# A change to a kernel

A Trainium2 kernel in raw Bass. Each change is traced through the code before it is run; then its result is given, and at the end why.

## The inputs

From the reference program:

~~~python
kernel_name = 'mk_early_fusion_d1_tok_img1024_r4_94a5b7'
~~~

The reference program's inputs, by name, type and shape:

~~~text
x: float32 [64, 3, 96, 96]
txt: float32 [64, 77, 256]
L0_tok_W: float32 [256, 768]
L0_tok_b: float32 [256]
L0_tok_cls_token: float32 [1, 1, 256]
L0_tok_pos_enc: float32 [1, 37, 256]
L0_attn_Wq: float32 [256, 256]
L0_attn_bq: float32 [256]
L0_attn_Wk: float32 [256, 256]
L0_attn_bk: float32 [256]
L0_attn_Wv: float32 [256, 256]
L0_attn_bv: float32 [256]
L0_attn_Wo: float32 [256, 256]
L0_attn_bo: float32 [256]
L0_ffn_gate_w: float32 [8, 256]
L0_ffn_w_gate: float32 [8, 128, 256]
L0_ffn_w_up: float32 [8, 128, 256]
L0_ffn_w_down: float32 [8, 256, 128]
~~~

## The kernel

This version passes the check below. Parts that the changes do not touch are left out, as marked.

~~~python
from contextlib import ExitStack
import numpy as np
import concourse.bass as bass
from concourse import mybir
F32 = mybir.dt.float32
F32R = mybir.dt.float32r
BF16 = mybir.dt.bfloat16
I32 = mybir.dt.int32
U32 = mybir.dt.uint32
ALU = mybir.AluOpType
ACT = mybir.ActivationFunctionType
AX_X = mybir.AxisListType.X
P = 128
IMAGES = 64
PAIRS = IMAGES // 2
PATCHES = 36
CLS_AT = PATCHES
TXT = 77
TOK = PATCHES + 1 + TXT
TOKENS = IMAGES * TOK
D = 256
KC = D // P
# ... lines 23 to 25 left out
DH = D // HEADS
HPC = P // DH
KVW = P + HPC
EXPERTS = 8
INNER = 128
# ... lines 31 to 37 stand in the diff
POS_N, POS_LOW = PATCHES + 3, 64
POS_K = POS_LOW + 48
TILES = (TOKENS + EXPERTS * (P - 1)) // P
NO_TOKEN = 1 << 20
EARLY_PAIRS = 23
# ... lines 43 to 48 left out
CONSTS = {
    "c_ident": (P, P), "c_earlier": (TOK, TOK), "c_mask": (P, KVW), "c_weight8": (TOK, EXPERTS),
# ... lines 51 to 56 left out
KGW = D + EXPERTS
RANK_AT, EARLY_AT = KC * KVW, 320
# ... lines 59 to 62 left out
DROP_W = KGW + D + D
X_RING = 3
class Turn:
# ... lines 66 to 78 left out
    def slot(self, ring):
        return self.c % ring
    def rounds(self, ring, back=0):
        return self.m * (self.unroll // ring) + (self.c - back) // ring + 1
def build(nc, x, txt, w_tok, pos, wq, bq, wkgv, wo, wo_rows, bias, drop, bias_kv, bo_col, wgu_in, wdown_in, ids, consts, slots, out):
    scratch = nc.dram_tensor("sorted_rows", (EXPERTS * REGION + P, ROW), F32, kind="Internal").ap()
    with ExitStack() as ctx:
        def sb(name, shape, dt=F32, at=ctx):
            return at.enter_context(nc.sbuf_tensor(name, shape, dt))
        def parts(name, shape, at=ctx):
# ... lines 89 to 94 left out
        wq_hi, wq_lo = parts("wq", [P, KC, D])
        wkgv_hi, wkgv_lo = parts("wkgv", [P, KC, KGW + D])
        wo_hi, wo_lo = parts("wo", [P, KC, KGW])
        wgu = sb("wgu", [P, EXPERTS, KC, 2 * INNER])
        bq_s = sb("bq_s", [P, KC])
# ... lines 100 to 102 left out
        bias_bf = sb("bias_bf", [P, KGW], BF16)
# ... lines 104 to 112 left out
        con, at = {}, 0
# ... lines 114 to 122 left out
        stats1 = sb("stats1", [TOK, 2, 6])
# ... lines 124 to 129 left out
        xnT_hi, xnT_lo = parts("xnT", [P, 2, KC, QW])
# ... lines 131 to 144 left out
        with ExitStack() as room:
# ... lines 146 to 148 left out
            pos_r = sb("pos_r", [POS_K, SEL_W + D], F32R, room)
            w_tok_hi, w_tok_lo = parts("w_tok", [P, FC, D], room)
            bias_s = sb("bias_s", [BIAS_R, KGW], at=room)
            drop_s = sb("drop_s", [P, DROP_W], at=room)
            bias_kv_s = sb("bias_kv_s", [1, 2 * D], at=room)
# ... lines 154 to 162 stand in the diff
            v_sb = sb("v_sb", [TOK, 2, KC, KVW], at=room)
            kv_sb = sb("kv_sb", [P, 2, KC, KVW], at=room)
            den = sb("den", [TOK, 2, HEADS], at=room)
            z = sb("z", [TOK, 2, HEADS], at=room)
            attn = sb("attn", [TOK, 2, D], at=room)
# ... lines 168 to 179 left out
            first = sb("first", [TOK, 2], at=room)
# ... lines 181 to 193 left out
        sizes = [4 * X_UNIT, FC * D, KC * (KGW + D), KC * D, KC * KGW, KC * D]
# ... lines 195 to 201 left out
        b_att = ps("b_att", [P, 2, 512])
        b_w = ps("b_w", [P, 2, 512])
        b_t = ps("b_t", [P, 512])
        b_x, b_gu = (b_v[:, :], b_t[:, :]), (b_kg[:, 0, :], b_kg[:, 1, :])
        def turn_a_bank(m):
            return (b_w, b_att)[m.slot(2)][:, 0, 0:DUO * P]
        def down_bank(m):
            return (b_w, b_att)[m.slot(2)][:, 1, 0:DUO * D]
        gate_mean, wo_gates, bo_gate = b_v[:, 0:EXPERTS], b_v[:, EXPERTS:3 * EXPERTS], b_v[0:BIAS_R, 3 * EXPERTS:4 * EXPERTS]
        def turn_attn_bank(p):
            return b_t if p < PAIRS - 1 else b_att[:, 0, :]
        def out_banks(p):
            return b_w if p < PAIRS - 1 else b_att
        def rank_bank(p):
            return b_att[0:TOK, int(p == PAIRS - 3), RANK_AT:RANK_AT + 2 * EXPERTS]
        early_held, early_ends = b_att[0:EXPERTS, 0, EARLY_AT:EARLY_AT + 1], b_att[0:1, 0, EARLY_AT:EARLY_AT + ENDS_W]
# ... lines 218 to 223 stand in the diff
        def tiles_of(m):
            return [Turn(0, DUO * m.n + k) for k in range(DUO)]
        s_const = sem("s_const")
        s_tokw = sem("s_tokw")
        s_tokw2 = sem("s_tokw2")
# ... lines 229 to 239 left out
        s_posb = sem("s_posb")
# ... lines 241 to 250 left out
        stats1_done = sem("stats1_done")
        mv1_ready = sem("mv1_ready")
# ... lines 253 to 255 left out
        xnT_hi_ready = sem("xnT_hi_ready")
        xnT_lo_ready = sem("xnT_lo_ready")
        q_done = sem("q_done")
        q_parts = sem("q_parts")
        q_ready = sem("q_ready")
# ... lines 261 to 267 left out
        apply_done = sem("apply_done")
# ... lines 269 to 273 left out
        attnT_lo_ready = sem("attnT_lo_ready")
# ... lines 275 to 287 left out
        logits_ready = sem("logits_ready")
# ... lines 289 to 325 left out
        def straight(steps, step):
            for i in steps:
                step(Turn(0, i))
# ... lines 329 to 335 left out
        def units(eng, unit, order):
            for what in order:
# ... lines 338 to 341 left out
                elif isinstance(what, int):
# ... lines 343 to 345 left out
        def row_pieces(pairs):
            pieces = []
            for image in range(2 * pairs[0], 2 * pairs[-1] + 2):
                first, end = image * PATCHES, (image + 1) * PATCHES
                for t in range(first // P, (end - 1) // P + 1):
                    pieces.append((image, t, max(first, t * P), min(end, (t + 1) * P)))
            return pieces
        def pos_bank(n):
            return (b_w[:, 0, :], b_w[:, 1, :], b_t[:, :], b_v[:, :], b_kg[:, 1, :])[n]
        def patch_bank(t):
            bank = (b_att, b_kg)[(t.c // 2) % 2]
# ... lines 357 to 359 left out
        def _(sp):
# ... lines 361 to 365 left out
            def load_text(n):
                p = Turn(0, n)
                if p.had(2):
                    sp.wait_ge(mv1_ready, p.upto(2))
                sp.dma_start(rows_all[CLS_AT + 1:TOK, 2 * n:2 * n + 2, 0:D],
                             txt[:, 2 * n:2 * n + 2]).then_inc(s_in[p.slot(2)], 16)
            def patch_rows(k):
                for image, t, first, end in row_pieces(ROW_SETS[k]):
                    at = first - image * PATCHES
                    sp.wait_ge(patches_ready, t + 1)
                    sp.dma_start(rows_all[at:at + end - first, image, 0:D],
                                 patch_out[first - t * P:end - t * P, t]).then_inc(patch_in[k], 16)
# ... lines 378 to 380 left out
            def load_down(n):
# ... lines 382 to 384 left out
                half = slice(n * EXPERTS // 2, (n + 1) * EXPERTS // 2)
                sp.dma_start(wdown[:, half], wdown_in.rearrange("p (e d) -> p e d", e=EXPERTS)[:, half]).then_inc(s_down_w, 16)
            def cls_rows(n):
                half = slice(n * IMAGES // 2, (n + 1) * IMAGES // 2)
# ... lines 389 to 402 left out
            sp.dma_start(bq_s[:], bq).then_inc(s_small, 16)
# ... lines 404 to 479 left out
        def _(pool):
            G = nc.gpsimd
            def rstd1_of(p):
                k = p % 8
                pool.wait_ge(s_prep, 1)
                pool.wait_ge(mv1_ready, p + 1)
                if p >= 1:
                    pool.wait_ge(rstd1_step, 5 * p)
                if p >= 8:
                    pool.wait_ge(logits_ready, p - 7)
                G.tensor_scalar(ve1[:, 0, :], mv1[:, p % 2, :, 1], LN_EPS, None, ALU.add).then_inc(rstd1_step, 1)
                G.tensor_scalar(ve1[:, 1, :], mv1[:, p % 2, :, 0], -1.0, None, ALU.mult).then_inc(rstd1_step, 1)
                pool.wait_ge(rstd1_step, 5 * p + 2)
                G.tensor_tensor(rstd1[:, k, :], ve1[:, 0, :], half_neg[0:TOK, :], ALU.pow).then_inc(rstd1_step, 1)
                pool.wait_ge(rstd1_step, 5 * p + 3)
                G.tensor_tensor(shift1[:, k, :], ve1[:, 1, :], rstd1[:, k, :], ALU.mult).then_inc(rstd1_step, 1)
                G.tensor_tensor(spread1[:, k, :], ve1[:, 0, :], rstd1[:, k, :], ALU.mult).then_inc(rstd1_step, 1)
            def rstd2_of(p):
# ... lines 498 to 505 left out
                G.tensor_scalar(ve2[:], mv2[:, k, :, 1], LN_EPS, None, ALU.add).then_inc(rstd2_step, 1)
# ... lines 507 to 519 left out
            def count_chosen(p):
# ... lines 521 to 524 left out
                G.tensor_tensor(so_far[0:TOK, (p + 1) % 2], so_far[0:TOK, p % 2], chosen[:, p % 2],
                                ALU.add).then_inc(so_far_ready, 1)
            def scatter(p):
# ... lines 528 to 530 left out
                G.tensor_scalar(route_w[:], tanh_top[:, p % 2, :], 1.0, 0.5, ALU.add, ALU.mult).then_inc(field_step, 1)
# ... lines 532 to 539 left out
                        out=scratch[0:EXPERTS * REGION, :],
                        out_offset=bass.IndirectOffsetOnAxis(ap=place[:, k, b:b + 1], axis=0),
                        in_=rows[:, k, b, :], in_offset=None).then_inc(scattered[k], 16)
            def step(i):
                if 0 <= i - 3:
# ... lines 545 to 552 stand in the diff
            done = [0]
            def bias_link(ins):
                ins.then_inc(bias_step, 1)
                done[0] += 1
                pool.wait_ge(bias_step, done[0])
            def bias_parts(columns):
                for r, first in enumerate(BIAS_ROWS):
                    below = slice(first, BIAS_R)
                    whole, part = bias_s[below, columns], bias_bf[below, columns]
                    bias_link(G.tensor_copy(part, whole))
                    if r < 2:
                        rest = slice(BIAS_ROWS[r + 1], BIAS_R)
# ... lines 565 to 572 left out
            bias_parts(slice(0, D))
            pool.wait_ge(s_weights, 16 * WEIGHT_DMAS)
            drop_first(wkgv_k[:, :, D:KGW], slice(D, KGW)).then_inc(dropped, 1)
            drop_first(wkgv_k[:, :, 0:D], slice(0, D)).then_inc(dropped, 1)
            drop_first(wkgv_k[:, :, KGW:], slice(KGW, KGW + D)).then_inc(dropped, 1)
            pool.wait_ge(dropped, 2)
            G.tensor_scalar(wkgv_k[0:1, 0, 0:D], bias_kv_s[:, 0:D], 1.0, None, ALU.add).then_inc(dropped, 1)
            pool.wait_ge(dropped, 4)
            G.tensor_copy(wkgv_k[0:1, 0, KGW:], bias_kv_s[:, D:]).then_inc(dropped, 1)
# ... lines 582 to 591 stand in the diff
            count_chosen(PAIRS - 2)
            scatter(PAIRS - 3)
            count_chosen(PAIRS - 1)
            rstd2_of(PAIRS - 2)
            top_value(PAIRS - 2)
# ... lines 597 to 612 left out
        def _(act):
            S = nc.scalar
            def unit(u):
# ... lines 616 to 619 left out
                S.copy(xp_hi[:, u.slot(X_RING)].rearrange("p f n -> p (f n)"), x_in[:, k * X_UNIT:(k + 1) * X_UNIT]).then_inc(x_hi_ready, 1)
            def turned(bank=b_t):
                return bank[:, 0:4 * TOK].rearrange("p (k t) -> p k t", k=KC)
            def attention_high(p):
# ... lines 624 to 626 left out
                S.copy(attnT_hi[:], turned(turn_attn_bank(p))).then_inc(attnT_hi_ready, 1)
            def tanh(p):
# ... lines 629 to 631 left out
                S.activation(tanh_top[:, p % 2, :], top_n[:, p % 2, :], ACT.Tanh, scale=0.5).then_inc(tanh_ready, 1)
            def centred(p):
                act.wait_ge(rstd2_step, 5 * p + 2)
                for b in range(2):
                    last = S.activation(rows[:, p % 4, b, 0:D], rows[:, p % 4, b, 0:D], ACT.Identity,
                                        bias=mean_neg[:, p % 4, b:b + 1])
                last.then_inc(centred_ready, 1)
            def normalised(p):
                act.wait_ge(rstd1_step, 5 * p + 5)
                if p >= 1:
                    act.wait_ge(turn_done, p)
                for b in range(2):
                    last = S.activation(xn[:, b, 1:], rows_all[0:TOK, 2 * p + b, 1:D], ACT.Identity,
                                        bias=shift1[:, p % 8, b:b + 1], scale=rstd1[:, p % 8, b:b + 1])
                last.then_inc(xn_ready, 1)
            def keys(p):
                act.wait_ge(kg_done, p + 1)
                if p >= 4:
                    act.wait_ge(logits_ready, p - 3)
                S.copy(gate_part[:, p % 4], b_kg[0:TOK, :, D:KGW]).then_inc(gate_part_ready, 1)
                if p >= 1:
                    act.wait_ge(k_ready, p)
                S.activation(k_exp[:], b_kg[0:TOK, :, 0:D], ACT.Exp, bias=one_neg[0:TOK, :]).then_inc(kv_parts, 1)
            def values(p):
# ... lines 656 to 658 left out
                S.copy(v_sb[:, :, :, 0:P].rearrange("p b k e -> p (b k) e"),
                       b_v[0:TOK, :].rearrange("p (a e) -> p a e", e=P)).then_inc(v_ready, 1)
            def denominators(p):
                act.wait_ge(apply_done, p + 1)
                if p >= 1:
                    act.wait_ge(z_done, p)
                heads = b_att[0:TOK, :, 0:KC * KVW].rearrange("p b (k w) -> p b k w", k=KC)
                S.activation(den[:].rearrange("p b (k h) -> p b k h", k=KC), heads[:, :, :, P:KVW], ACT.Identity,
# ... lines 667 to 702 stand in the diff
                S.copy(w_tok_hi[:, half].rearrange("p f d -> p (f d)"), w_tok_raw[:, at]).then_inc(w_hi, 1)
            def positions(n):
                act.wait_ge(pos_done, n + 2)
                S.copy(posb[:, 2 * n:2 * n + 2].rearrange("p t d -> p (t d)"), pos_bank(n)).then_inc(posb_ready, 1)
            def positions_last():
                act.wait_ge(pos_done, 1)
                S.copy(posb[:, POS_TILES - 1], pos_bank(4)[:, 0:D]).then_inc(posb_ready, 1)
                S.copy(cls_row[:], pos_bank(4)[0:1, D:2 * D]).then_inc(posb_ready, 1)
            def weight_high(n):
# ... lines 712 to 716 left out
                raw, hi = ((wkgv_raw, wkgv_hi), (wq_raw, wq_hi), (wo_raw, wo_hi))[n]
                S.copy(hi[:].rearrange("p k d -> p (k d)"), raw).then_inc(weight_hi, 1)
            act.wait_ge(bias_step, 1)
            for row in BIAS_ROWS:
                act.dma_start(bias_s[row:row + 1, :], bias).then_inc(s_bias, 16)
# ... lines 722 to 729 left out
            positions(2)
            unit(Turn(0, 3))
            positions(3)
            for n in range(4, PT):
                unit(Turn(0, n))
# ... lines 735 to 740 stand in the diff
            def duo_step(j):
                if (j - 1).within(DUOS):
                    m = j - 1
                    act.wait_ge(turn_a_done, m.upto())
                    if m.had(3):
                        act.wait_ge(down_done, m.upto(3))
                    S.copy(duo(actT, m, 3), turn_a_bank(m).rearrange("p (t n) -> p t n", t=DUO)).then_inc(actT_ready, 1)
                if j.within(DUOS):
                    m = j
                    act.wait_ge(gu_done, m.upto())
                    for t in tiles_of(m):
                        last = S.activation(silu_g[:, t.slot(4)], b_gu[m.slot(2)][:, t.slot(2) * D:t.slot(2) * D + INNER], ACT.Silu,
                                            scale=rows_all[:, t.n, GAIN:GAIN + 1])
                    last.then_inc(silu_ready, 1)
                if (j + 2).within(DUOS):
                    m = j + 2
                    act.wait_ge(turn_x_done, m.upto())
                    S.copy(duo(xsT, m, 3).rearrange("p t k n -> p (t k n)"), b_x[m.slot(2)]).then_inc(xsT_ready, 1)
            attention_high(PAIRS - 2)
            S.activation(silu_ahead[:], bq_s[:, 0:1], ACT.Silu)
# ... lines 761 to 773 left out
        def _(dve):
            V = nc.vector
            def low(to, whole, high):
                return V.tensor_tensor(to, whole, high.bitcast(F32), ALU.subtract)
# ... lines 778 to 783 left out
            V.memset(xn[:, :, 0:1], 1.0)
            V.memset(ones_bf[:], 1.0).then_inc(s_prep, 1)
            def w_tok_part(h):
                half, at = slice(h * FC // 2, (h + 1) * FC // 2), slice(h * FC // 2 * D, (h + 1) * FC // 2 * D)
                dve.wait_ge(w_hi, h + 1)
# ... lines 789 to 798 stand in the diff
                low(pos_r[POS_LOW:, SEL_W:], pos_s[POS_LOW:, SEL_W:], pos_r[POS_LOW:, SEL_W:]).then_inc(pos_split, 1)
            def tables():
                dve.wait_ge(s_const, 16 * CONST_DMAS)
                V.tensor_copy(earlier[:], con["c_earlier"])
                for k in range(2):
                    last = V.tensor_copy(so_far[:, k], con["c_region"].rearrange("p (b e) -> p b e", b=2))
                last.then_inc(s_posb, 1)
            def patches_out(t):
# ... lines 807 to 809 left out
                V.tensor_tensor(patch_out[:, t.n], patch_bank(t), posb[:, t.n % POS_TILES], ALU.add).then_inc(patches_ready, 1)
            def unit(u):
                k = u.slot(4)
                dve.wait_ge(x_hi_ready, u.upto())
                low(xp_lo[:, u.slot(X_RING)].rearrange("p f n -> p (f n)"), x_in[:, k * X_UNIT:(k + 1) * X_UNIT],
# ... lines 815 to 817 left out
            def stats(src, to, mv, done, ready, p):
                for b in range(2):
                    last = V.bn_stats(to[:, b, :], src(b))
                last.then_inc(done, 1)
                dve.wait_ge(done, p + 1)
                for b in range(2):
                    last = V.bn_aggr(mv[:, b, :], to[:, b, :])
                last.then_inc(ready, 1)
            def turned(bank=b_t):
                return bank[:, 0:4 * TOK].rearrange("p (k t) -> p k t", k=KC)
            def stats_1(p):
                for k, pairs in enumerate(ROW_SETS):
                    if p == pairs[0]:
                        dve.wait_ge(patch_in[k], 16 * len(row_pieces(pairs)))
                if p == 0:
                    dve.wait_ge(s_cls_rows, 16)
                if p == PAIRS // 2:
                    dve.wait_ge(s_cls_rows, 32)
# ... lines 836 to 845 stand in the diff
            def masked(p):
                dve.wait_ge(kvm_done, p + 1)
                if p >= 1:
                    dve.wait_ge(apply_done, p)
                V.tensor_tensor(kv_sb[:].rearrange("p b k w -> p (b k) w"),
# ... lines 851 to 861 stand in the diff
                    dve.wait_ge(kvm_done, p)
                V.scalar_tensor_tensor(k_sb[:], k_exp[:], 1.0, b_kg[0:TOK, :, 0:D], ALU.min, ALU.max).then_inc(k_ready, 1)
            def residual(p):
                dve.wait_ge(wo_done, p + 1)
                if p >= 4:
                    dve.wait_ge(scattered[p % 4], 32 * (p // 4))
                V.tensor_tensor(rows[:, p % 4, :, 0:D], out_banks(p)[0:TOK, :, 0:D],
                                rows_all[0:TOK, 2 * p:2 * p + 2, 0:D], ALU.add).then_inc(h2_ready, 1)
            def gate_logits(p):
                dve.wait_ge(wo_done, p + 1)
                dve.wait_ge(gate_part_ready, p + 1)
                for b in range(2):
                    last = V.scalar_tensor_tensor(logits[:, p % 2, b, :], out_banks(p)[0:TOK, b, D:KGW], rstd1[:, p % 8, b:b + 1],
                                                  gate_part[:, p % 4, b, :], ALU.mult, ALU.add)
                last.then_inc(logits_ready, 1)
# ... lines 877 to 881 left out
            def attention(p):
# ... lines 883 to 885 left out
                dve.wait_ge(apply_done, p + 1)
                if p >= 1:
                    dve.wait_ge(turn_attn_done, p)
                heads = b_att[0:TOK, :, 0:KC * KVW].rearrange("p b (k w) -> p b k w", k=KC)
# ... lines 890 to 896 left out
            def route(p):
                dve.wait_ge(logits_ready, p + 1)
# ... lines 899 to 907 left out
                V.tensor_reduce(first[:], ranked[:], AX_X, ALU.max).then_inc(first_ready, 1)
# ... lines 909 to 912 left out
                V.tensor_tensor(chosen[:, p % 2], ranked[:],
                                first[:].rearrange("p (b a) -> p b a", a=1).to_broadcast([TOK, 2, EXPERTS]),
                                ALU.is_equal).then_inc(chosen_ready, 1)
            def places(p):
# ... lines 917 to 923 left out
                for b in range(2):
                    last = V.tensor_tensor_reduce(place_e[:, b, :], rank_bank(p)[:, b * EXPERTS:(b + 1) * EXPERTS],
                                                  chosen[:, p % 2, b, :], 1.0, 0.0, ALU.mult, ALU.add,
# ... lines 927 to 937 left out
            def early_ends_out():
# ... lines 939 to 941 left out
                early_link(V.tensor_scalar(early_f[:, 1:2], early_before, -1.0, float(EARLY_TILES), ALU.mult, ALU.add), 4)
            def over_slots(ap):
                return ap.rearrange("p (a e) -> p a e", a=1).to_broadcast([1, EARLY_TILES, EXPERTS])
            def early_slots():
# ... lines 946 to 948 left out
                V.tensor_reduce(slot_e[:], past[:], AX_X, ALU.add)
                early_link(V.tensor_tensor(past_n[:], past[:], over_slots(ends[:, 0, EXPERTS:2 * EXPERTS]), ALU.mult), 7)
            def early_rows():
                early_link(V.tensor_reduce(slot_s[:], past_n[:], AX_X, ALU.add), 8)
                early_link(V.scalar_tensor_tensor(slot_r[:], slot_s[:], -float(P), slots_s[:, EARLY_TILES * EXPERTS:],
                                                  ALU.mult, ALU.add), 9)
                early_link(V.scalar_tensor_tensor(slot_r2[:], slot_e[:], float(REGION), slot_r[:], ALU.mult, ALU.add), 10)
                V.tensor_copy(slot_row[:, 0:EARLY_TILES], slot_r2[:])
                V.tensor_copy(slot_expert[:, 0:EARLY_TILES], slot_e[:]).then_inc(early_ready, 1)
            def step(i):
                if 0 <= i - 1:
                    masked(i - 1)
                if i == EARLY_PAIRS + 4:
                    early_count()
                if i == EARLY_PAIRS + 5:
                    early_ends_out()
                if 0 <= i - 4:
                    places(i - 4)
                if i == EARLY_PAIRS + 5:
                    early_slots()
                if i == EARLY_PAIRS + 6:
# ... lines 970 to 990 stand in the diff
                dve.wait_ge(gate_pe, 1)
                V.tensor_tensor(gate_c[:], wkgv_k[:, :, D:KGW], gate_mean.rearrange("p (k e) -> p k e", k=1).to_broadcast([P, KC, EXPERTS]),
                                ALU.subtract).then_inc(gate_step, 1)
            def gate_columns():
                dve.wait_ge(gate_pe, 2)
                dve.wait_ge(s_bias, 16 * len(BIAS_ROWS))
                V.tensor_copy(wo_gate, wo_gates.rearrange("p (k e) -> p k e", k=KC)).then_inc(gate_step, 1)
                V.tensor_copy(bias_s[:, D:KGW], bo_gate).then_inc(bo_gate_ready, 1)
            def weight_low(n):
                whole, high, to = ((wkgv_raw, wkgv_hi, wkgv_lo), (wq_raw, wq_hi, wq_lo), (wo_raw, wo_hi, wo_lo))[n]
                dve.wait_ge(weight_hi, n + 1)
                low(to[:].rearrange("p k d -> p (k d)"), whole, high[:].rearrange("p k d -> p (k d)")).then_inc(weight_step, 1)
            def room_setup():
                for n in (PT - 2, PT - 1):
                    patches_out(Turn(0, n))
                dve.wait_ge(patches_ready, PT)
                V.memset(v_sb[:, :, :, P:], 1.0)
# ... lines 1008 to 1015 stand in the diff
                if j.within(DUOS):
                    m = j
                    dve.wait_ge(silu_ready, m.upto())
                    if m.had(2):
                        dve.wait_ge(turn_a_done, m.upto(2))
# ... lines 1021 to 1025 left out
                if (j - 1).within(DUOS):
# ... lines 1027 to 1031 left out
                    for t in tiles_of(m):
                        at = t.slot(2) * D
                        last = V.scalar_tensor_tensor(result[:, t.slot(RESULT_RING)], rows_all[:, t.n, 0:D], rows_all[:, t.n, MEAN:MEAN + 1],
                                                      down_bank(m)[:, at:at + D], ALU.add, ALU.add)
# ... lines 1036 to 1039 left out
            def late_count():
                dve.wait_ge(table_pe, 1)
                V.tensor_copy(tail_at[:], region_ends).then_inc(table_ready, 1)
                table_link(V.tensor_scalar(held_i[:, 0:1], region_end, con["c_regcol"][:, 0:1], float(P - 1), ALU.subtract, ALU.add), 1)
# ... lines 1044 to 1046 left out
            def late_slots():
# ... lines 1048 to 1051 left out
                V.tensor_reduce(slot_e[:], past[:], AX_X, ALU.add)
                table_link(V.tensor_tensor(past_n[:], past[:], over_slots(ends[:, 1, EXPERTS:2 * EXPERTS]), ALU.mult), 7)
            def late_rows():
                table_link(V.tensor_reduce(slot_s[:], past_n[:], AX_X, ALU.add), 8)
                table_link(V.scalar_tensor_tensor(slot_r[:], slot_s[:], -float(P), slots_s[:, EARLY_TILES * EXPERTS:],
                                                  ALU.mult, ALU.add), 9)
                table_link(V.scalar_tensor_tensor(slot_r2[:], slot_e[:], float(REGION), slot_r[:], ALU.mult, ALU.add), 10)
                V.tensor_scalar(slot_row[:, EARLY_TILES:], slot_r2[:], ends[:, 1, 2 * EXPERTS:], float(EXPERTS * REGION),
                                ALU.add, ALU.min)
                V.tensor_scalar(slot_expert[:, EARLY_TILES:], slot_e[:], float(EXPERTS - 1), None, ALU.min).then_inc(table_ready, 1)
# ... lines 1062 to 1068 stand in the diff
            gate_logits(PAIRS - 2)
            places(PAIRS - 3)
            route(PAIRS - 2)
            attention_low(PAIRS - 1)
            stats_2(PAIRS - 2)
# ... lines 1074 to 1086 left out
        def _(pe):
            T = nc.tensor
            def product(to, left, right, start, stop):
                (left_hi, left_lo), (right_hi, right_lo) = left, right
                T.matmul(to, left_hi, right_hi, start=start, stop=False)
                T.matmul(to, left_hi, right_lo, start=False, stop=False)
                return T.matmul(to, left_lo, right_hi, start=False, stop=stop)
            def unit(u):
# ... lines 1095 to 1098 left out
                for f in range(FC):
                    if u.fixed and u.n == 0 and f % (FC // 2) == 0:
                        pe.wait_ge(w_lo, f // (FC // 2) + 1)
                    last = product(patch_bank(u), (xp_hi[:, xk, f, :], xp_lo[:, xk, f, :]),
                                   (w_tok_hi[:, f, :], w_tok_lo[:, f, :]), f == 0, f == FC - 1)
                last.then_inc(unit_done, 1)
            def rank(p):
# ... lines 1106 to 1110 left out
                elif p == PAIRS - 3:
# ... lines 1112 to 1114 left out
                if p == PAIRS - 2:
                    pe.wait_ge(attnT_lo_ready, PAIRS)
                if p == PAIRS - 1:
                    pe.wait_ge(logits_ready, PAIRS)
                ranks = rank_bank(p)
                T.matmul(ranks, earlier[:], chosen[:, p % 2].rearrange("p b e -> p (b e)"), start=True, stop=False)
                T.matmul(ranks[:, EXPERTS:], ones_bf[0:TOK, :], chosen[:, p % 2, 0, :], start=False, stop=False)
                for b in range(2):
                    last = T.matmul(ranks, ones_bf[:, :], so_far[:, p % 2, b:b + 1, :].to_broadcast([P, 2, EXPERTS]),
                                    start=False, stop=(b == 1))
                last.then_inc(rank_done, 1)
            def key_value(p):
# ... lines 1127 to 1131 left out
                    pe.wait_ge(attn_ready, p)
                for b in range(2):
                    for c in range(KC):
                        last = T.matmul(b_att[:, b, c * KVW:(c + 1) * KVW], k_sb[:, b, c * P:(c + 1) * P],
                                        v_sb[:, b, c, :], start=True, stop=True)
# ... lines 1137 to 1143 stand in the diff
                    for b in range(2):
# ... lines 1145 to 1152 stand in the diff
                    pe.wait_ge(gate_part_ready, p)
# ... lines 1154 to 1173 stand in the diff
                    to = out_banks(p)[0:TOK, b, 0:KGW]
                    T.matmul(to, ones_bf[:], bias_bf[:], start=True, stop=False)
                    for c in range(KC):
                        at = slice(b * TOK, (b + 1) * TOK)
                        last = product(to, (attnT_hi[:, c, at], attnT_lo[:, c, at]), (wo_hi[:, c, :], wo_lo[:, c, :]),
                                       False, c == KC - 1)
# ... lines 1180 to 1197 stand in the diff
                    for b in range(2):
# ... lines 1199 to 1214 stand in the diff
                pe.wait_ge(attn_ready, EARLY_PAIRS + 3)
                for b in range(2):
                    last = T.matmul(early_held, so_far[:, EARLY_PAIRS % 2, b, :], ones_bf[:, 0:1], start=(b == 0), stop=(b == 1))
                last.then_inc(early_pe, 1)
            def early_slots():
                pe.wait_ge(early_chain, 3)
                pe.wait_ge(attn_ready, EARLY_PAIRS + 4)
                T.matmul(early_ends, early_f[:, 0:1], con["c_tri"], start=True, stop=True)
                T.matmul(early_before, con["c_before"], early_f[:, 0:1], start=True, stop=True).then_inc(early_pe, 1)
            def step(i):
                if i == EARLY_PAIRS + 4:
                    early_count()
                if i == EARLY_PAIRS + 5:
                    early_slots()
                if 0 <= i - 4:
                    rank(i - 4)
                if 0 <= i - 1:
                    key_value(i - 1)
# ... lines 1233 to 1247 stand in the diff
                pe.wait_ge(posb_ready, 6)
                for k in range(KC):
                    last = T.matmul(gate_mean, average[:], wkgv_k[:, k, D:KGW], start=(k == 0), stop=(k == KC - 1))
                last.then_inc(gate_pe, 1)
            def gate_weights():
                pe.wait_ge(gate_step, 1)
                for c in range(KC):
                    for k in range(KC):
                        at = k * D + c * P
                        T.matmul(wo_gates[:, c * EXPERTS:(c + 1) * EXPERTS], wo_rows_s[:, at:at + P], gate_c[:, k, :],
                                 start=(k == 0), stop=(k == KC - 1))
                for k in range(KC):
                    last = T.matmul(bo_gate, bo_s[:, k, :], gate_c[:, k, :], start=(k == 0), stop=(k == KC - 1))
# ... lines 1261 to 1267 stand in the diff
                return T.matmul(bank[:, at:at + D], pos_r[:, start:start + P], pos_r[:, SEL_W:], start=True, stop=True)
            def positions():
                pe.wait_ge(pos_split, 2)
                position(POS_TILES - 1, pos_bank(4), 0)
                T.matmul(pos_bank(4)[0:1, D:2 * D], pos_r[:, SEL_W - 1:SEL_W], pos_r[:, SEL_W:],
                         start=True, stop=True).then_inc(pos_done, 1)
                for n in range(4):
                    position(2 * n, pos_bank(n), 0)
# ... lines 1276 to 1283 stand in the diff
            for i in range(PAIRS):
                step(i)
            expert_of = [[pe.alloc_register(f"expert{g}_{k}") for k in range(EXPERT_LOAD)] for g in range(2)]
            def load_experts(g):
                if g * EXPERT_LOAD < EARLY_TILES:
# ... lines 1289 to 1294 left out
            def gate_up(m, n):
                t = tiles_of(m)[n]
                e, to = expert(t), b_gu[m.slot(2)][:, n * D:n * D + 2 * INNER]
                for k in range(KC):
                    last = T.matmul(to, xsT[:, t.slot(6), k, :], wgu[:, bass.ds(e, 1), k, :], start=(k == 0), stop=(k == KC - 1))
                return last
            def turn_act(m):
                pe.wait_ge(act_ready, m.upto())
                if m.n == 0:
                    pe.wait_ge(logits_ready, PAIRS - 1)
                if m.n == 1:
                    pe.wait_ge(place_ready, PAIRS)
                for t in tiles_of(m):
                    last = T.transpose(turn_a_bank(m)[:, t.slot(2) * P:(t.slot(2) + 1) * P], act_u[:, t.slot(4)], ident)
                last.then_inc(turn_a_done, 1)
            def turn_rows(m):
                if m.n == 0:
                    pe.wait_ge(v_ready, PAIRS)
                if m.n == 1:
                    pe.wait_ge(attnT_lo_ready, PAIRS - 1)
                pe.wait_ge(row_loaded[m.n % 4], 16 * DUO * (m.n // 4 + 1))
                for t in tiles_of(m):
                    for k in range(KC):
                        at = (t.slot(2) * KC + k) * P
                        last = T.transpose(b_x[m.slot(2)][:, at:at + P], rows_all[:, t.n, k * P:(k + 1) * P], ident)
                last.then_inc(turn_x_done, 1)
            def down(m):
# ... lines 1322 to 1326 left out
                for t in tiles_of(m):
                    e = expert(t)
                    last = T.matmul(down_bank(m)[:, t.slot(2) * D:(t.slot(2) + 1) * D], actT[:, t.slot(6)],
# ... lines 1330 to 1352 left out
            def late_count():
                pe.wait_ge(so_far_ready, PAIRS)
                for b in range(2):
                    T.matmul(region_ends, ones_bf[:, 0:1], so_far[:, PAIRS % 2, b, :], start=(b == 0), stop=(b == 1))
                for b in range(2):
                    last = T.matmul(region_end, so_far[:, PAIRS % 2, b, :], ones_bf[:, 0:1], start=(b == 0), stop=(b == 1))
                last.then_inc(table_pe, 1)
            def late_slots():
                pe.wait_ge(table_step, 4)
                T.matmul(tile_ends, tiles_f[:, 1:2], con["c_tri"], start=True, stop=False)
                T.matmul(tile_ends, early_f[:, 2:3], con["c_gap"], start=False, stop=True).then_inc(table_pe, 1)
# ... lines 1364 to 1401 left out
    packed, at = np.zeros((P, CONST_W), f), 0
# ... lines 1403 to 1420 left out
def biases(bo):
    s = zeros(1, KGW)
    s[0, 0:D] = bo
    return s
def bias_columns(bo):
    s = zeros(P, KC, BIAS_R)
    for row in BIAS_ROWS:
        s[:, :, row] = bo.reshape(KC, P).T
# ... lines 1429 to 1432 left out
    at = np.concatenate([np.arange(1, PATCHES + 1), [0], np.arange(PATCHES + 1, TOK)])
    return (np.arange(IMAGES)[None, :] * TOK + at[:, None]).astype(np.int32)
def kernel(**inputs):
# ... lines 1436 to 1444 left out
    layout = {
        "x": patches.transpose(0, 3, 2, 1).reshape(PT, P, -1),
        "txt": v["txt"].transpose(1, 0, 2),
        "w_tok": chunks(v["tok_W"].T).reshape(P, -1),
        "pos": stacked(_np.concatenate([selectors(), _np.concatenate([
            v["tok_pos_enc"][0, 1:], v["tok_b"][None], v["tok_cls_token"].reshape(1, D), v["tok_pos_enc"][0, 0:1]])], axis=1)),
        "wq": chunks(v["attn_Wq"].T).reshape(P, -1),
        "bq": v["attn_bq"].reshape(KC, P).T,
        "wkgv": chunks(_np.concatenate([v["attn_Wk"].T, v["ffn_gate_w"].T, v["attn_Wv"].T], axis=1)).reshape(P, -1),
        "wo": chunks(_np.concatenate([v["attn_Wo"].T, zeros(D, EXPERTS)], axis=1)).reshape(P, -1),
        "wo_rows": chunks(v["attn_Wo"]).reshape(P, -1),
        "bias": biases(v["attn_bo"]),
# ... lines 1457 to 1476 left out
~~~

## The check

Each version is built for the chip and then run in the instruction-level simulator with its race detector on. The run must end, and the outputs must be finite and agree with the reference within bounds. A version can fail by a data race, a semaphore race, a deadlock, NaN or inf, wrong values, a read of memory that it has not written, or a refusal by the build. The simulator fills memory that was never written with NaN and refuses most reads of bytes that still belong to an earlier tile.

## Change 1, to the kernel above

~~~diff
--- before.py
+++ after.py
@@ -31,7 +31,8 @@
 REGION = TOKENS + P
 ROW = D + 4
 MEAN, GAIN, ID = D, D + 1, D + 2
-QW = 256
+GROUP = 2
+QW = GROUP * 2 * TOK
 PT = IMAGES * PATCHES // P
 POS_TILES = 9
 SEL_W = P + PATCHES + 1
@@ -154,9 +155,9 @@
             bo_s = sb("bo_s", [P, KC, BIAS_R], at=room)
             average = sb("average", [P, P], at=room)
         with ExitStack() as room:
-            q_exp = sb("q_exp", [P, KC, 2 * TOK], at=room)
-            q_relu = sb("q_relu", [P, KC, 2 * TOK], at=room)
-            qT = sb("qT", [P, KC, 2 * TOK], at=room)
+            q_exp = sb("q_exp", [P, QW], at=room)
+            q_relu = sb("q_relu", [P, QW], at=room)
+            qT = sb("qT", [P, 2, KC, QW], at=room)
             k_exp = sb("k_exp", [TOK, 2, D], at=room)
             k_sb = sb("k_sb", [TOK, 2, D], at=room)
             gate_part = sb("gate_part", [TOK, 4, 2, EXPERTS], at=room)
@@ -218,6 +219,9 @@
         early_before = b_att[0:EXPERTS, 0, EARLY_AT + 32:EARLY_AT + 33]
         region_ends, region_end = b_att[0:1, 1, RANK_AT:RANK_AT + EXPERTS], b_att[0:EXPERTS, 1, EARLY_AT:EARLY_AT + 1]
         tile_ends = b_att[0:1, 1, EARLY_AT + 32:EARLY_AT + 32 + ENDS_W]
+        def of_pair(ring, p):
+            first = p % GROUP * 2 * TOK
+            return ring[:, p // GROUP % 2, :, first:first + 2 * TOK]
         def duo(ring, m, rounds=2):
             first = m.slot(rounds) * DUO
             return ring[:, first:first + DUO]
@@ -545,8 +549,8 @@
                     rstd2_of(i - 3)
                 if 0 <= i - 4:
                     scatter(i - 4)
-                if 0 <= i + 2 < PAIRS:
-                    rstd1_of(i + 2)
+                if 0 <= i + 3 < PAIRS:
+                    rstd1_of(i + 3)
                 if 0 <= i - 3:
                     top_value(i - 3)
                     count_chosen(i - 3)
@@ -582,10 +586,11 @@
             drop_first(wq_k, slice(KGW + D, DROP_W)).then_inc(dropped, 1)
             pool.wait_ge(bo_gate_ready, 1)
             bias_parts(slice(D, KGW))
+            step(-3)
             step(-2)
             step(-1)
             pool.wait_ge(s_const, 16 * CONST_DMAS)
-            pool.wait_ge(s_posb, 2)
+            pool.wait_ge(s_posb, 1)
             pool.wait_ge(patches_ready, PT)
             for i in range(PAIRS + 1):
                 step(i)
@@ -667,36 +672,37 @@
                              bias=z_eps[0:TOK, :]).then_inc(den_done, 1)
             def tokens_high(p):
                 act.wait_ge(turn_done, p + 1)
-                if p >= 2:
-                    act.wait_ge(q_done, p - 1)
-                S.copy(xnT_hi[:, p % 2, :, 0:2 * TOK], turned()).then_inc(xnT_hi_ready, 1)
-            def queries(p):
-                act.wait_ge(q_done, p + 1)
-                if p >= 1:
-                    act.wait_ge(q_ready, p)
-                for c in range(KC):
-                    at = b_w[:, c, 0:2 * TOK]
-                    S.activation(q_exp[:, c, :], at, ACT.Exp, bias=bq_s[:, c:c + 1])
-                    last = S.activation(q_relu[:, c, :], at, ACT.Relu, bias=bq_s[:, c:c + 1])
-                last.then_inc(q_parts, 1)
+                if p >= 4:
+                    act.wait_ge(q_done, p - 2)
+                S.copy(of_pair(xnT_hi, p), turned()).then_inc(xnT_hi_ready, 1)
+            def queries(h):
+                c = h % KC
+                act.wait_ge(q_done, h + 1)
+                if h >= 1:
+                    act.wait_ge(q_ready, h)
+                S.activation(q_exp[:], b_w[:, c, 0:QW], ACT.Exp, bias=bq_s[:, c:c + 1])
+                S.activation(q_relu[:], b_w[:, c, 0:QW], ACT.Relu, bias=bq_s[:, c:c + 1]).then_inc(q_parts, 1)
             def step(i):
                 if 0 <= i - 2:
                     attention_high(i - 2)
                 if 0 <= i - 4:
                     tanh(i - 4)
-                if 0 <= i + 1 < PAIRS:
-                    normalised(i + 1)
+                if 0 <= i + 2 < PAIRS:
+                    normalised(i + 2)
                 if 0 <= i:
                     keys(i)
+                if i == 0:
+                    queries(0)
+                if 0 <= i:
                     values(i)
+                if 0 <= i + 2 < PAIRS:
+                    tokens_high(i + 2)
                 if 0 <= i - 3:
                     centred(i - 3)
                 if 0 <= i - 1:
                     denominators(i - 1)
-                if 0 <= i + 1 < PAIRS:
-                    tokens_high(i + 1)
-                if 0 <= i:
-                    queries(i)
+                if 0 <= i < PAIRS - 1:
+                    queries(i + 1)
             def w_tok_part(h, arrived):
                 half, at = slice(h * FC // 2, (h + 1) * FC // 2), slice(h * FC // 2 * D, (h + 1) * FC // 2 * D)
                 act.wait_ge(arrived, 16)
@@ -735,6 +741,7 @@
                 if 12 <= n < 15:
                     weight_high(n - 12)
             act.wait_ge(s_small, 16 * SMALL_DMAS)
+            step(-2)
             step(-1)
             for i in range(PAIRS):
                 step(i)
@@ -789,10 +796,6 @@
                 low(w_tok_lo[:, half].rearrange("p f d -> p (f d)"), w_tok_raw[:, at],
                     w_tok_hi[:, half].rearrange("p f d -> p (f d)")).then_inc(w_lo, 1)
             def position():
-                for k in range(2):
-                    V.memset(xnT_hi[:, k, :, 2 * TOK:].bitcast(F32), 0.0)
-                    last = V.memset(xnT_lo[:, k, :, 2 * TOK:].bitcast(F32), 0.0)
-                last.then_inc(s_posb, 1)
                 dve.wait_ge(s_pos, 16)
                 V.tensor_copy(pos_r[:], pos_s[:]).then_inc(pos_split, 1)
                 dve.wait_ge(pos_split, 1)
@@ -836,10 +839,12 @@
                 dve.wait_ge(s_in[p % 2], 16 * (p // 2 + 1))
                 if p >= 2:
                     dve.wait_ge(rstd1_step, 5 * (p - 1))
+                if 1 <= p <= 3:
+                    dve.wait_ge(mv1_ready, p)
                 stats(lambda b: rows_all[0:TOK, 2 * p + b, 0:D], stats1, mv1[:, p % 2], stats1_done, mv1_ready, p)
             def tokens_low(p):
                 dve.wait_ge(xnT_hi_ready, p + 1)
-                low(xnT_lo[:, p % 2, :, 0:2 * TOK], turned(), xnT_hi[:, p % 2, :, 0:2 * TOK]).then_inc(xnT_lo_ready, 1)
+                low(of_pair(xnT_lo, p), turned(), of_pair(xnT_hi, p)).then_inc(xnT_lo_ready, 1)
             def attention_low(p):
                 dve.wait_ge(attnT_hi_ready, p + 1)
                 low(attnT_lo[:], turned(turn_attn_bank(p)), attnT_hi[:]).then_inc(attnT_lo_ready, 1)
@@ -851,11 +856,12 @@
                                 b_att[:, :, 0:KC * KVW].rearrange("p b (k w) -> p b k w", k=KC),
                                 mask.rearrange("p (a w) -> p a w", a=1).to_broadcast([P, 2 * KC, KVW]),
                                 ALU.mult).then_inc(kv_ready, 1)
-            def queries(p):
-                dve.wait_ge(q_parts, p + 1)
-                if p >= 1:
-                    dve.wait_ge(apply_done, p)
-                V.scalar_tensor_tensor(qT[:], q_exp[:], 1.0, q_relu[:], ALU.min, ALU.add).then_inc(q_ready, 1)
+            def queries(h):
+                g = h // KC
+                dve.wait_ge(q_parts, h + 1)
+                if g >= 2:
+                    dve.wait_ge(apply_done, GROUP * (g - 1))
+                V.scalar_tensor_tensor(qT[:, g % 2, h % KC], q_exp[:], 1.0, q_relu[:], ALU.min, ALU.add).then_inc(q_ready, 1)
             def keys(p):
                 dve.wait_ge(kv_parts, p + 1)
                 if p >= 1:
@@ -970,21 +976,21 @@
                     early_rows()
                 if 0 <= i - 2:
                     attention_low(i - 2)
-                if 0 <= i - 1:
-                    queries(i - 1)
-                if 0 <= i + 2 < PAIRS:
-                    stats_1(i + 2)
+                if 0 <= i:
+                    queries(i)
+                if 0 <= i + 3 < PAIRS:
+                    stats_1(i + 3)
                 if 0 <= i - 3:
                     route(i - 3)
                 if 0 <= i:
                     keys(i)
+                if 0 <= i + 2 < PAIRS:
+                    tokens_low(i + 2)
                 if 0 <= i - 2:
                     residual(i - 2)
                     gate_logits(i - 2)
                 if 0 <= i - 1:
                     attention(i - 1)
-                if 0 <= i + 1 < PAIRS:
-                    tokens_low(i + 1)
                 if 0 <= i - 2:
                     stats_2(i - 2)
             def gate_centred():
@@ -1008,8 +1014,9 @@
                 V.memset(rows[:, :, :, ID + 1:], 0.0).then_inc(room_ready, 1)
             units(dve, unit, [
                 position, lambda: w_tok_part(0), 0, lambda: w_tok_part(1), 1, 2, 3, 4, 5, tables, *range(6, 10),
-                gate_centred, 10, 11, gate_columns, 12, lambda: weight_low(0), 13, lambda: weight_low(1), lambda: step(-2), 14,
-                lambda: weight_low(2), 15, 16, 17, lambda: step(-1), room_setup])
+                gate_centred, 10, 11, gate_columns, 12, lambda: weight_low(0), 13, lambda: weight_low(1), lambda: stats_1(0), 14,
+                lambda: weight_low(2), lambda: stats_1(1), 15, 16, 17, lambda: tokens_low(0), lambda: stats_1(2),
+                lambda: tokens_low(1), room_setup])
             for i in range(PAIRS):
                 step(i)
             def duo_step(j):
@@ -1062,7 +1069,6 @@
             masked(PAIRS - 1)
             places(PAIRS - 4)
             attention_low(PAIRS - 2)
-            queries(PAIRS - 1)
             route(PAIRS - 3)
             attention(PAIRS - 1)
             residual(PAIRS - 2)
@@ -1137,7 +1143,7 @@
                 last.then_inc(kvm_done, 1)
             def turn_attention(p):
                 pe.wait_ge(attn_ready, p + 1)
-                pe.wait_ge(xnT_lo_ready, min(p + 3, PAIRS))
+                pe.wait_ge(xnT_lo_ready, min(p + 4, PAIRS))
                 if p == PAIRS - 1:
                     pe.wait_ge(attnT_lo_ready, p)
                 for c in range(KC):
@@ -1145,8 +1151,10 @@
                         at = (2 * c + b) * TOK
                         last = T.transpose(turn_attn_bank(p)[:, at:at + TOK], attn[:, b, c * P:(c + 1) * P], ident[0:TOK, 0:TOK])
                 last.then_inc(turn_attn_done, 1)
-            def project(p):
-                k_, tokens = p % 2, [slice(b * TOK, (b + 1) * TOK) for b in range(2)]
+            def tokens_of(p, b, k):
+                at = slice(b * TOK, (b + 1) * TOK)
+                return of_pair(xnT_hi, p)[:, k, at], of_pair(xnT_lo, p)[:, k, at]
+            def project_keys(p):
                 pe.wait_ge(xnT_lo_ready, p + 1)
                 if p >= 1:
                     pe.wait_ge(k_ready, p)
@@ -1154,20 +1162,19 @@
                 for b in range(2):
                     to = b_kg[0:TOK, b, 0:KGW]
                     for k in range(KC):
-                        last = product(to, (xnT_hi[:, k_, k, tokens[b]], xnT_lo[:, k_, k, tokens[b]]),
-                                       (wkgv_hi[:, k, 0:KGW], wkgv_lo[:, k, 0:KGW]), k == 0, k == KC - 1)
+                        last = product(to, tokens_of(p, b, k), (wkgv_hi[:, k, 0:KGW], wkgv_lo[:, k, 0:KGW]), k == 0, k == KC - 1)
                 last.then_inc(kg_done, 1)
+            def project_values(p):
                 if p >= 1:
                     pe.wait_ge(v_ready, p)
                 for b in range(2):
                     to = b_v[0:TOK, b * D:(b + 1) * D]
                     for k in range(KC):
-                        last = product(to, (xnT_hi[:, k_, k, tokens[b]], xnT_lo[:, k_, k, tokens[b]]),
-                                       (wkgv_hi[:, k, KGW:], wkgv_lo[:, k, KGW:]), k == 0, k == KC - 1)
+                        last = product(to, tokens_of(p, b, k), (wkgv_hi[:, k, KGW:], wkgv_lo[:, k, KGW:]), k == 0, k == KC - 1)
                 last.then_inc(kvp_done, 1)
             def project_out(p):
                 pe.wait_ge(attnT_lo_ready, p + 1)
-                pe.wait_ge(q_parts, min(p + 2, PAIRS))
+                pe.wait_ge(q_parts, min(p + 3, PAIRS))
                 if p == PAIRS - 1:
                     pe.wait_ge(place_ready, p - 1)
                 for b in range(2):
@@ -1180,18 +1187,18 @@
                 last.then_inc(wo_done, 1)
             def apply(p):
                 pe.wait_ge(kv_ready, p + 1)
-                pe.wait_ge(q_ready, p + 1)
+                pe.wait_ge(q_ready, KC * (p // GROUP + 1))
                 if p >= 3:
                     pe.wait_ge(place_ready, p - 2)
                 for b in range(2):
                     for c in range(KC):
-                        last = T.matmul(b_att[0:TOK, b, c * KVW:(c + 1) * KVW], qT[:, c, b * TOK:(b + 1) * TOK],
+                        last = T.matmul(b_att[0:TOK, b, c * KVW:(c + 1) * KVW], of_pair(qT, p)[:, c, b * TOK:(b + 1) * TOK],
                                         kv_sb[:, b, c, :], start=True, stop=True)
                 last.then_inc(apply_done, 1)
             def turn_tokens(p):
                 pe.wait_ge(xn_ready, p + 1)
-                if p >= 3:
-                    pe.wait_ge(attnT_lo_ready, p - 2)
+                if p >= 4:
+                    pe.wait_ge(attnT_lo_ready, p - 3)
                 elif p >= 1:
                     pe.wait_ge(xnT_lo_ready, p)
                 for k in range(KC):
@@ -1199,16 +1206,17 @@
                         at = (2 * k + b) * TOK
                         last = T.transpose(b_t[:, at:at + TOK], xn[:, b, k * P:(k + 1) * P], ident[0:TOK, 0:TOK])
                 last.then_inc(turn_done, 1)
-            def queries(p):
-                if p >= 2:
-                    pe.wait_ge(logits_ready, p - 1)
-                elif p == 1:
+            def queries(h):
+                g, c = h // KC, h % KC
+                pe.wait_ge(xnT_lo_ready, GROUP * (g + 1))
+                if h >= 3:
+                    pe.wait_ge(logits_ready, h - 2)
+                elif h == 2:
                     pe.wait_ge(q_parts, 1)
-                for c in range(KC):
-                    for k in range(KC):
-                        w = slice(c * P, (c + 1) * P)
-                        last = product(b_w[:, c, 0:QW], (wq_hi[:, k, w], wq_lo[:, k, w]),
-                                       (xnT_hi[:, p % 2, k, :], xnT_lo[:, p % 2, k, :]), k == 0, k == KC - 1)
+                w = slice(c * P, (c + 1) * P)
+                for k in range(KC):
+                    last = product(b_w[:, c, 0:QW], (wq_hi[:, k, w], wq_lo[:, k, w]),
+                                   (xnT_hi[:, g % 2, k, :], xnT_lo[:, g % 2, k, :]), k == 0, k == KC - 1)
                 last.then_inc(q_done, 1)
             def early_count():
                 pe.wait_ge(so_far_ready, EARLY_PAIRS)
@@ -1233,15 +1241,19 @@
                 if 0 <= i - 2:
                     turn_attention(i - 2)
                 if 0 <= i:
-                    project(i)
+                    project_keys(i)
+                if i == 0:
+                    queries(0)
+                if 0 <= i:
+                    project_values(i)
+                if 0 <= i + 2 < PAIRS:
+                    turn_tokens(i + 2)
                 if 0 <= i - 2:
                     project_out(i - 2)
                 if 0 <= i - 1:
                     apply(i - 1)
-                if 0 <= i + 1 < PAIRS:
-                    turn_tokens(i + 1)
-                if 0 <= i:
-                    queries(i)
+                if 0 <= i < PAIRS - 1:
+                    queries(i + 1)
             def gate_centre():
                 pe.wait_ge(s_prep, 1)
                 pe.wait_ge(dropped, 1)
@@ -1261,7 +1273,6 @@
                 last.then_inc(gate_pe, 1)
             def early_step(n):
                 pe.wait_ge(s_const, 16 * CONST_DMAS)
-                pe.wait_ge(s_posb, 1)
                 step(n)
             def position(t, bank, at):
                 start = t * P % PATCHES
@@ -1276,8 +1287,8 @@
                     position(2 * n + 1, pos_bank(n), D).then_inc(pos_done, 1)
             positions()
             units(pe, unit, [0, 1, 2, lambda: pe.wait_ge(posb_ready, 2), *range(3, 9), gate_centre, 9, 10, gate_weights,
-                             *range(11, 17), lambda: early_step(-1), 17])
-            pe.wait_ge(s_posb, 2)
+                             *range(11, 16), lambda: early_step(-2), 16, lambda: early_step(-1), 17])
+            pe.wait_ge(s_posb, 1)
             pe.wait_ge(weight_step, 3)
             pe.wait_ge(bias_step, 12)
             pe.wait_ge(patches_ready, PT)
~~~

### Trace

1. The hunks, in diff order.
 - `QW` goes from 256 to 2\*2\*114 = 456, so the `xnT` parts grow.
 - `q_exp` and `q_relu` become [P, 456]; `qT` becomes [P, 2, 2, 456].
 - New `of_pair` selects ring slot `p // 2 % 2` and columns 0 or 228.
 - Pool: `rstd1_of` runs at i+3, `step(-3)` is added, and the `s_posb` wait drops to 1.
 - ACT: `tokens_high` and `normalised` run at i+2; `queries(h)` handles one half of a two-pair group; `step(-2)` is added.
 - DVE: the padding memsets and their `s_posb` increment go; `stats_1` runs at i+3 with a new `mv1_ready` wait; `tokens_low` runs at i+2; `queries(i)` moves; the prologue is rewritten; the tail `queries` goes.
 - PE: `project` is split in two; the waits of `turn_attention`, `project_out`, `apply`, `turn_tokens` and `queries` change; so do the step order and prologue.

2. Sizes and operands. `b_w[:, c, 0:456]` takes 1824 of a bank's 2048 bytes, and 456 moving columns is under 512. `q_exp` and `q_relu` keep 456 floats per partition. `qT` grows by 5472 bytes and the two `xnT` parts by 6400 together. The SBUF total cannot be formed from the printed lines. `turned()` and `of_pair(xnT_lo, p)` are both [P, 2, 228]. `of_pair(qT, p)[:, c, b * TOK:...]` gives 114 columns in the order in which the projection streamed them. Shapes agree.

3. Removed padding. Does `queries(h)` read unwritten columns of `xnT`? It waits `xnT_lo_ready >= 2(g+1)`, so pairs 2g and 2g+1 have filled columns 0..227 and 228..455. For h=0 the count is 2, reached by the prologue's `tokens_low(0)` and `tokens_low(1)`. No column is unwritten.

4. `s_posb`. The removed increment leaves the one in `tables`, after the `earlier` and `so_far` copies. The Pool and PE waits for 1 therefore mean that tables exist. The dropped wait in `early_step` guarded only the padding.

5. `xnT` reuse. `tokens_high(4)` overwrites pair 0's half, slot 0, after `q_done >= 2`. Those are queries 0 and 1; `queries(1)` ends PE step 0, after `project_values(0)`. The Trainium skill's TensorE page states that matmuls complete in program order, so the projections are finished too. `tokens_high(5)` needs 3, and `queries(2)` ends step 1, after pair 1's projections. For p=31, `q_done >= 29` covers `queries(28)`, after `project_values(27)`. `tokens_low` follows `xnT_hi_ready`, so the low part is ordered through it.

6. `qT` reuse. `queries(4)` on DVE has g=2 and waits `apply_done >= 2`, so pairs 0 and 1 have been read. The last group, g=15, waits 28, covering pairs 26 and 27 of g=13. `apply(p)` waits `q_ready >= 2(p//2+1)`: p=0 needs 2, p=31 needs 32. `q_exp` has one buffer; ACT waits `q_ready >= h` before rewriting it. Closed.

7. Bank `b_w`. At PE step i, `project_out(i-2)` writes both halves after `q_parts >= i+1`, which is every query issued so far. `queries(i+1)` then waits `logits_ready >= i-1`, so `gate_logits(i-2)` and the earlier `residual(i-2)` have read. For h=2 there is no `project_out` yet, and `q_parts >= 1` frees bank 0. h=0 and h=1 follow `posb_ready >= 6` in the gate prologue. ACT may read half c while PE writes the other half, a different bank, so no collision arises.

8. Bank `b_t`. Before `turn_tokens(p)` the last user is `turn_attention(p-4)`, matched by `attnT_lo_ready >= p-3`; for p=1..3 it is `turn_tokens(p-1)`, matched by `xnT_lo_ready >= p`. For p up to 28, before `turn_attention(p)` comes `turn_tokens(p+3)`, matched by `min(p + 4, PAIRS)`. Prologue units use `b_att` and `b_kg`, so transposes between them are harmless.

9. `stats1` is a single buffer, and the stats calls now sit close together. Can `bn_stats(p)` run over `bn_aggr(p-1)`? For p=1..3 the new wait `mv1_ready >= p` settles it. For p=4, at step 1, `masked(0)` has waited `kvm_done`, which follows `k_ready` from `keys(0)`, issued after stats 3 on the FIFO DVE. Later steps repeat that. `mv1[:, p % 2]` is protected by `rstd1_step >= 5(p-1)`.

10. Prologue deadlock? PE after unit 15 runs `turn_tokens(0)`, needing `xn_ready` 1, hence ACT `step(-2)` and Pool's `rstd1_of(0)`, hence `stats_1(0)`, placed before. ACT's last unit needs an `xp_hi` slot that PE's unit 14 frees. DVE `tokens_low(0)` then gets `xnT_hi_ready` 1. PE unit 16 and `turn_tokens(1)` follow, the latter on `xnT_lo_ready` 1. `stats_1(2)` needs only `rstd1_step` 5, its text and its rows; `tokens_low(1)` follows. The printed links close. `ROW_SETS` and SP's order of `load_text(2)` against `patch_rows` are left out: `stats_1(2)` now precedes `room_setup`, so a late text load would matter, but this cannot be tested here.

11. Steady deadlock, step i. PE `turn_tokens(i+2)` needs `rstd1_of(i+2)` from Pool step i-1 and `stats_1(i+2)` from DVE step i-1. `apply(i-1)` with i-1 even needs DVE `queries(i)`, fed by ACT and PE `queries(i)` of step i-1. That one needed `tokens_low(i+1)` and `gate_logits(i-3)`, both of DVE step i-1. At step 0, DVE `queries(0)` precedes `keys(0)`, but ACT and PE issue `queries(0)` without needing DVE's `keys(0)`. No cycle. The last query, h=31, is issued at PE and ACT step 30 and consumed at DVE step 31, so the removed tail call is accounted for.

12. Moved room addresses. The larger `qT` pushes `v_sb` up, perhaps onto `bias_s` or `drop_s`. Its memset in `room_setup` follows `tokens_low(0)`, which depends on `rstd1_step` 5, issued by Pool after its `bias_link` waits. PE's `gate_weights` reads were waited through `gate_pe` 2, and `patches_ready` covers `w_tok`. ACT's first room writes follow `kg_done` 1. Ordered at either address.

13. Weighing. No printed line yields a fault. The riskiest new access is the overwrite of an `xnT_hi` half by `tokens_high(p)`, closed by `act.wait_ge(q_done, p - 2)`. Remaining doubt lies in the unseen SP order, `ROW_SETS` and the SBUF total. The forecast is a pass.

Verdict before the run: it passes the check (chance of passing: 73 in 100).

### Result

The version passed the check. It also gave the right result on a Trainium2 chip.

## Why change 1 passed

A near version failed with a data race:

~~~text
RaceCondition: Single-core race (core 0)
WRITE(stats1) without proper synchronization with prior op READ(stats1) which is DVE instruction #49, but this WRITE is only synchronized with DVE instructions through #48.
Prior Instruction I-4052 : DVE BNStatsAggregate wait:S[stats1_done]>=1 out=[dt.float32@mv1_set:[[8, 114], [1, 2]]] in=[dt.float32@stats1_set:[[12, 114], [1, 6]]] 
Current Instruction I-4062 : DVE BNStats wait:S[s_in1]>=16 out=[dt.float32@stats1_set:[[12, 114], [1, 6]]] in=[dt.float32@rows_all_set+520:[[16640, 114], [1, 256]]] 
~~~

From that version to this one:

~~~diff
--- before.py
+++ after.py
@@ -840,4 +840,6 @@
                 if p >= 2:
                     dve.wait_ge(rstd1_step, 5 * (p - 1))
+                if 1 <= p <= 3:
+                    dve.wait_ge(mv1_ready, p)
                 stats(lambda b: rows_all[0:TOK, 2 * p + b, 0:D], stats1, mv1[:, p % 2], stats1_done, mv1_ready, p)
             def tokens_low(p):
~~~

`stats1` is one buffer for every pair, and the change brings `stats_1(1)` closer to `stats_1(0)` in the DVE order.

`bn_stats` of pair p overwrites `stats1` while `bn_aggr` of pair p-1 may still read it. `rstd1_step >= 5 * (p - 1)` starts at p = 2 and proves only that pair p-2 has been consumed. The added `dve.wait_ge(mv1_ready, p)` under `1 <= p <= 3` supplies the missing order, because `mv1_ready` is incremented by pair p-1's last `bn_aggr`.

The near version differs only in these two lines. Its message names prior I-4052, the aggregate of pair 0 (`stats1_done`>=1), and I-4062, which reads `rows_all_set+520`, pair 1's first row at row width 260. The write was synchronized through DVE instruction #48, while the read is #49.

The deciding rule comes from the message: position in the DVE queue does not order this write after that read. The Vector page measures the similar read-after-write case.

Before the change, `14`, `lambda: weight_low(2)`, 15, 16 and 17 stood between the two stats calls; waits inside those units likely gave the order, but some of their lines are left out. Whether the near version would go wrong on a chip was not run. This version was right on a Trainium2 chip.

The trace in hindsight. The forecast was right. Step 9 decided it: it asked whether `bn_stats(p)` could overtake `bn_aggr(p-1)` and closed p = 1 to 3 with the added wait. Its p = 4 argument needs `key_value` waits that are left out.

Step 10, "`stats_1(2)` needs only `rstd1_step` 5, its text and its rows", is false: it also waits `mv1_ready` for 2.

Step 11, "That one needed `tokens_low(i+1)`", is false there: with i odd, `queries(i)` waits for count 2((i-1)/2+1) = i+1, met by `tokens_low(i)` of DVE step i-2. Neither slip makes a cycle.

Steps 10 and 12 lean on left-out SP order and room layout. The pass settles the open doubts about SP order, `ROW_SETS` and SBUF space.

To carry over. When a change moves successive uses of a single-buffered DVE scratch closer together, check that each overwrite comes after a wait or an explicit drain that proves the previous use's last reader complete, by that reader's own semaphore or, as for p = 4 here, through one raised after a later DVE instruction; the DVE queue order did not satisfy the checker here.
